# A change to a kernel

A Trainium2 kernel in raw Bass. Each change is traced through the code before it is run; then its result is given, and at the end why.

## The inputs

From the reference program:

~~~python
kernel_name = 'mk_flamingo_gated_d4_seqx_r4_d1a5c8'
~~~

The reference program's inputs, by name, type and shape:

~~~text
x: float32 [2, 1024, 256]
ctx_1024: float32 [2, 64, 256]
fside_BxS2_0: float32 [2, 64]
mask_BxSxS2_ik1: int32 [2, 1024, 64]
g_xattn: float32 [4]
g_ffn: float32 [4]
L0_xattn_Wq: float32 [256, 256]
L0_xattn_Wk: float32 [256, 256]
L0_xattn_Wv: float32 [256, 256]
L0_xattn_Wo: float32 [256, 256]
L0_ffn_Wg: float32 [8, 256]
L0_ffn_W1: float32 [8, 256, 1024]
L0_ffn_b1: float32 [8, 1024]
L0_ffn_W2: float32 [8, 1024, 256]
L0_ffn_b2: float32 [8, 256]
L1_xattn_Wq: float32 [256, 256]
L1_xattn_Wk: float32 [256, 256]
L1_xattn_Wv: float32 [256, 256]
L1_xattn_Wo: float32 [256, 256]
L1_ffn_ln1_w: float32 [256]
L1_ffn_ln2_w: float32 [256]
L1_ffn_Wq: float32 [256, 256]
L1_ffn_bq: float32 [256]
L1_ffn_Wk: float32 [256, 64]
L1_ffn_bk: float32 [64]
L1_ffn_Wv: float32 [256, 64]
L1_ffn_bv: float32 [64]
L1_ffn_qn_w: float32 [16]
L1_ffn_kn_w: float32 [16]
L1_ffn_Wg: float32 [16, 16]
L1_ffn_bg: float32 [16]
L1_ffn_Wo: float32 [256, 256]
L1_ffn_bo: float32 [256]
L1_ffn_Wr: float32 [256, 8]
L1_ffn_br: float32 [8]
L1_ffn_W1: float32 [8, 256, 1024]
L1_ffn_b1: float32 [8, 1024]
L1_ffn_W2: float32 [8, 512, 256]
L1_ffn_b2: float32 [8, 256]
L2_xattn_Wq: float32 [256, 256]
L2_xattn_bq: float32 [256]
L2_xattn_Wk: float32 [256, 256]
L2_xattn_bk: float32 [256]
L2_xattn_Wv: float32 [256, 256]
L2_xattn_bv: float32 [256]
L2_ffn_weight_q: int8 [256, 256]
L2_ffn_weight_scale: float32 [256]
L2_ffn_bias: float32 [256]
L3_xattn_ln_media_w: float32 [256]
L3_xattn_ln_media_b: float32 [256]
L3_xattn_ln_lat_w: float32 [256]
L3_xattn_ln_lat_b: float32 [256]
L3_xattn_Wq: float32 [256, 512]
L3_xattn_Wk: float32 [256, 512]
L3_xattn_Wv: float32 [256, 512]
L3_xattn_Wout: float32 [512, 256]
L3_ffn_gate_w: float32 [16, 256]
L3_ffn_w1: float32 [16, 128, 256]
L3_ffn_w2: float32 [16, 256, 128]
L3_ffn_sfc1: float32 [512, 256]
L3_ffn_sfc2: float32 [512, 256]
L3_ffn_sfc3: float32 [256, 512]
~~~

## The kernel

This version passes the check below. Parts that the changes do not touch are left out, as marked.

~~~python
from contextlib import ExitStack
import numpy as np
import concourse.bass as bass
from concourse import mybir
ALU = mybir.AluOpType
ACT = mybir.ActivationFunctionType
AX = mybir.AxisListType
F32 = mybir.dt.float32
F32R = mybir.dt.float32r
BF16 = mybir.dt.bfloat16
I32 = mybir.dt.int32
U32 = mybir.dt.uint32
I8 = mybir.dt.int8
NT = 16
CAP = 538
NB1, NB3 = 23, 47
RXA = 34 * 128
# ... lines 18 to 20 left out
SML = {}
# ... lines 22 to 37 left out
        self.sem, self.n = sem, 0
def settle(e, own, ins):
    own.n += 1
    ins.then_inc(own.sem, 1)
    e.wait_ge(own.sem, own.n)
# ... lines 43 to 55 left out
def build(nc, d, out):
    with ExitStack() as ctx:
# ... lines 58 to 60 left out
        psum = ctx.enter_context(nc.psum_tensor("psum", [128, 8, 512], F32))
        def sem(name):
            return ctx.enter_context(nc.semaphore(name))
        def sems(name, n):
            return [sem(f"{name}{i}") for i in range(n)]
# ... lines 66 to 68 left out
        xb0, yb0 = dram("xb0", RXA), dram("yb0", 8 * CAP)
        xb1, yb1 = dram("xb1", NB1 * 128), dram("yb1", NB1 * 128)
        xb3, yb3 = dram("xb3", NB3 * 128), dram("yb3", NB3 * 128)
        def view(off, *dims, mem=arena):
            n = int(np.prod(dims))
            v = mem[:, off:off + n]
            if len(dims) == 1:
                return v
            names = "abcdef"[:len(dims)]
            return v.rearrange(f"p ({' '.join(names)}) -> p {' '.join(names)}",
                               **{k: s for k, s in zip(names, dims)})
# ... lines 80 to 82 left out
        XN = view(4096, NT, 256)
        oXT, oAW, oW, oR, oC = 8192, 12288, 16384, 32768, 49152
        XT = view(oXT, 2, 2048)
        oS = oC + NCST
        cst = lambda n: view(oC + CST[n][0], CST[n][1])
        sml = lambda n: view(oS + SML[n][0], SML[n][1])
# ... lines 89 to 105 left out
        xn = lambda t: XN[:, t, :]
# ... lines 107 to 112 left out
        s_x, s_bn, s_rs, s_xn = sem("x_tile"), sem("bn_stats"), sem("rstd"), sem("xn_tile")
        s_tp, s_xt = sem("turned"), sem("xt_cols")
        def mm(e, o, l, r, start, stop):
            return e.matmul(o, l, r, start=start, stop=stop, skip_group_check=True)
# ... lines 117 to 119 left out
        def pool_rstd(e, n, t, eps=1e-5, scale=1.0):
            e.wait_ge(s_bn, n)
            settle(e, pool, e.tensor_scalar(VE[:, t:t + 1], MV[:, t, 1:2], scale, eps, ALU.mult, ALU.add))
            e.tensor_tensor(RS[:, t:t + 1], VE[:, t:t + 1], cst("nhalf")[:, 0:1], ALU.pow).then_inc(s_rs, 1)
        def dve_norm(e, n, t, src=xs):
            e.wait_ge(s_rs, n)
            e.tensor_scalar(xn(t), src(t), MV[:, t, 0:1], RS[:, t:t + 1], ALU.subtract, ALU.mult).then_inc(s_xn, 1)
# ... lines 127 to 133 left out
        def pe_turn(e, r, i, need, src=xn):
            pt = psum[:, 6 + i % 2, :].rearrange("p (t k q) -> p t k q", t=2, k=2)
            e.wait_ge(*need)
            if i >= 2:
                e.wait_ge(s_xt, 8 * r + r // 7 + i - 1)
            for t in range(2):
                for k in range(2):
                    m = e.transpose(pt[:, t, k, :], src(2 * i + t)[:, 128 * k:128 * k + 128], ident)
            m.then_inc(s_tp, 1)
        def act_turn(e, r, i, cols=None):
            pt = psum[:, 6 + i % 2, :].rearrange("p (t k q) -> p t k q", t=2, k=2)
            ov = XT[:, :, 256 * i:256 * i + 256].rearrange("p k (t q) -> p t k q", t=2)
            e.wait_ge(s_tp, 8 * r + r // 7 + i + 1)
            if cols is None:
                e.activation(ov, pt, ACT.Copy).then_inc(s_xt, 1)
            else:
                for k in range(2):
                    m = e.activation(ov[:, :, k, :], pt[:, :, k, :], ACT.Identity, bias=cols[1][:, k:k + 1],
                                     scale=cols[0][:, k:k + 1])
                m.then_inc(s_xt, 1)
# ... lines 154 to 199 left out
        VP = view(oR + 6144, 2, 8, 34)
# ... lines 201 to 205 left out
        ON = view(oXT, 2, 256)
# ... lines 207 to 221 left out
        s_pv, s_on, s_to, s_ot, s_wo = sem("values"), sem("o_normed"), sem("o_turned"), sem("o_kept"), sem("o_prod")
# ... lines 223 to 277 left out
        def dve_heads(e, L):
# ... lines 279 to 294 left out
            for h in range(2):
                for b in range(2):
                    ov = (VP if L else VP0)[64 * h:64 * h + 64, b, :, 16 * h:16 * h + 16]
# ... lines 298 to 304 left out
        def dve_normalise(e, L, t, bank):
# ... lines 306 to 309 left out
            ov = ON[:, t % 2, :].rearrange("p (q h c) -> p q h c", q=8, h=2)
# ... lines 311 to 430 left out
        def pe_xattn(e, L):
            pe_heads(e, L)
            B = 16 * L
            for i in range(NT + 5):
# ... lines 435 to 458 left out
                if 0 <= t < NT:
                    e.wait_ge(s_ea, 16 * (L - 1) + t + 1)
                    e.wait_ge(s_ed, 16 * (L - 1) + t + 1)
                    if t:
                        e.wait_ge(s_on, PVB[L] + t)
# ... lines 464 to 466 left out
        def act_xattn(e, L):
            act_heads(e, L)
            for i in range(NT + 4):
                t = i - 2
                if 0 <= t < NT:
# ... lines 472 to 474 left out
                    e.activation(EV[:, t % 2, 0:4, :], psum[:, 4, :].rearrange("p (q n) -> p q n", q=4),
                                 ACT.Copy).then_inc(s_ea, 1)
# ... lines 477 to 485 left out
        def dve_xattn(e, L):
# ... lines 487 to 490 left out
            for i in range(NT + 5):
# ... lines 492 to 516 left out
                if 0 <= t < NT:
                    dve_normalise(e, L, t, 6)
                    if L == 2:
                        e.wait_ge(s_on, PVB[L] + t + 1)
                        e.scalar_tensor_tensor(out=xs(t), in0=ON[:, t % 2, :], scalar=TG[:, L:L + 1], in1=xs(t),
                                               op0=ALU.mult, op1=ALU.add).then_inc(s_x, 1)
                        dve_next_norm(e, 2 * L + 1, t)
        def pool_xattn(e, L):
            pool_heads(e, L)
            lag = 5 if L == 1 else 3
            for i in range(1, NT + lag):
# ... lines 528 to 532 left out
                t = i - lag
                if 0 <= t < NT:
# ... lines 535 to 541 stand in the diff
            for k in range(2):
                m = mm(e, PL[:, t, :], XT[:, k, 128 * t:128 * t + 128], w[:, E * k:E * k + E], k == 0, k == 1)
            if t == NT - 1:
                m.then_inc(s_lg, 1)
        def pe_turn_logits(e, r, need, src, w, E):
            PL = psum[:, 0, 0:NT * E].rearrange("p (t e) -> p t e", t=NT)
            for i in range(9):
                if i < 8:
                    pe_turn(e, r, i, need(i), src)
                if i:
                    pe_logits(e, r, 2 * i - 2, PL, w, E)
                    pe_logits(e, r, 2 * i - 1, PL, w, E)
# ... lines 554 to 601 left out
        def dve_pick(e, OH, add, E, KT, o, dst):
# ... lines 603 to 606 left out
                settle(e, dve, e.tensor_tensor(TMP, TMP, OH, ALU.mult))
            else:
                settle(e, dve, e.tensor_tensor(TMP, R, OH, ALU.mult))
            settle(e, dve, e.tensor_reduce(dst, TMP.rearrange("p e k -> p k e"), AX.X, ALU.add))
        def pool_scatter(e, n, buf, src, idx, cols, bound):
            for c in range(cols):
                e.indirect_dma_start(
                    buf, bass.IndirectOffsetOnAxis(idx[:, c:c + 1], 0), src(c % NT), None,
                    bounds_check=bound, oob_is_err=False).then_inc(s_sct[n], 16)
        def pool_gather(e, buf, idx, col, dst, s):
            e.indirect_dma_start(dst, None, buf, bass.IndirectOffsetOnAxis(idx[:, col:col + 1], 0)).then_inc(s_gth[s], 16)
# ... lines 618 to 623 left out
        f0_IS, f0_IG = view(o + 16328, 32).bitcast(U32), f0_IDF[:, 0, :].bitcast(U32)
        W1P, W2P = rview(oW + 8192, 2, 2, 1024), rview(oW + 12288, 2, 8, 256)
        XP, HP = rview(oXT, 2, 2, CAP + 2), rview(o + 4160, 2, 8, CAP + 2)
        f0_B2, f0_Y = view(oXT + 2160, 2, 256), view(oXT + 2672, 3, 256)
        f0_Xg, f0_HF = view(o + 1600, 2, 5, 256), view(o + 12800, 2, CAP + 2)
# ... lines 629 to 634 left out
        s_f0b = sems("b2_in", 2)
        def raw_w1(x, k):
            return view(oW + 4096 * (x % 2), 2, 1024)[:, k]
        def raw_w2(x, h):
            return view(oW + 4096 * (x % 2) + 2048, 2, 1024)[:, h]
        def parts_w2(h):
            return tuple(w[:, 4 * h:4 * h + 4].rearrange("p f n -> p (f n)") for w in (W2P[:, 0], W2P[:, 1]))
        def act_hi(e, dst, src, sig):
            e.activation(dst, src, ACT.Copy).then_inc(sig, 1)
# ... lines 644 to 736 left out
        def act_ffn0(e):
# ... lines 738 to 749 left out
            for x in range(8):
                for f in range(8):
# ... lines 752 to 755 left out
                    e.activation(hf.rearrange("p (c n) -> p c n", c=2), psum[:, bk:bk + 2, 0:270], ACT.Gelu,
                                 bias=sml("b1c")[:, 8 * x + f:8 * x + f + 1]).then_inc(s_gelu, 1)
                    if f % 2 == 0:
# ... lines 759 to 761 left out
                        e.activation(HP[:, 0, f, :], hf, ACT.Copy).then_inc(s_ha, 1)
# ... lines 763 to 767 left out
        def dve_ffn0(e):
            PL = psum[:, 0, 0:128].rearrange("p (t e) -> p t e", t=NT)
# ... lines 770 to 786 left out
            e.tensor_copy(f0_IG, POS).then_inc(s_slot, 1)
# ... lines 788 to 796 left out
            e.wait_ge(s_slot, 1)
# ... lines 798 to 831 left out
            for t in range(NT):
                for k in range(2):
                    s = (2 * t + k) % 8
                    e.wait_ge(s_gth[s], 16 * (t // 4 + 1))
# ... lines 836 to 839 left out
                m.then_inc(s_x, 1)
                dve_next_norm(e, 2, t)
        def pool_ffn0(e):
            e.wait_ge(s_slot, 1)
            e.wait_ge(s_zero, N_ZERO)
            pool_scatter(e, 0, xb0, xn, f0_IS, 32, 8 * CAP - 1)
            for s in range(3):
                e.wait_ge(s_rout[s], 16 * len(range(s, 40, 3)))
            e.wait_ge(s_dn, 40)
            for t in range(NT + 3):
                if t < NT:
                    if t >= 4:
                        e.wait_ge(s_x, 16 + t - 3)
                    for k in range(2):
                        pool_gather(e, yb0, f0_IG, NT * k + t, f0_G[:, (2 * t + k) % 8, :], (2 * t + k) % 8)
                if t >= 3:
                    pool_rstd(e, 32 + t - 2, t - 3)
        def sp_ffn0(e):
            def load_w(x):
                e.wait_ge(s_w1d, 2 * (x - 1))
                e.wait_ge(s_w2d, 2 * (x - 1))
                e.dma_start(view(oW + 4096 * (x % 2), 4096), d["w0"][x]).then_inc(s_w0[x % 2], 16)
            def load_rows(x):
                if x >= 2:
                    e.wait_ge(s_tu, 3 * (x - 1))
                e.dma_start(f0_Xg[:, x % 2, 0:4, :], xb0[CAP * x:CAP * x + 512, :].rearrange(
                    "(a p) n -> p a n", p=128)).then_inc(s_rin[x % 2], 16)
                e.dma_start(f0_Xg[0:26, x % 2, 4, :], xb0[CAP * x + 512:CAP * x + CAP, :]).then_inc(s_rin[x % 2], 16)
# ... lines 868 to 873 left out
            e.wait_ge(s_sct[0], 16 * 32)
# ... lines 875 to 879 left out
            for x in range(8):
# ... lines 881 to 884 left out
                for a in range(5):
                    n = 128 if a < 4 else 26
                    e.wait_ge(s_yd, 5 * x + a + 1)
                    e.dma_start(yb0[CAP * x + 128 * a:CAP * x + 128 * a + n, :], f0_Y[0:n, ny % 3, :]).then_inc(
# ... lines 889 to 893 left out
            e.dma_start(view(oAW, 2048), d["aw"][2]).then_inc(s_aw[0], 16)
# ... lines 895 to 916 left out
        H2 = view(o + 8192, NT, 256)
# ... lines 918 to 921 left out
        f1_Lg, f1_SLOT, f1_SLI = view(f1_w + 256, NT, 8), view(f1_w + 2460, 16), view(f1_w + 2476, 16).bitcast(U32)
# ... lines 923 to 935 left out
        s_bin, s_wm, s_bh = sem("bias_in"), sem("moe_w_in"), sem("bias_parts")
# ... lines 937 to 940 left out
        def sp_ffn1(e):
            e.wait_ge(s_x, 48)
# ... lines 943 to 1204 left out
        def dve_ffn1(e):
# ... lines 1206 to 1306 left out
            for g in range(4):
                for t in range(4 * g, 4 * g + 4):
                    e.wait_ge(s_wo1, t + 1)
                    e.tensor_tensor(xn(t), psum[:, 2 + t % 4, 0:256], xn(t), ALU.add).then_inc(s_xa, 1)
                e.wait_ge(s_rs2, g + 2)
                for t in range(4 * g, 4 * g + 4):
                    e.tensor_scalar(H2[:, t, :], xn(t), RS2[:, t:t + 1], None, ALU.mult).then_inc(s_h2, 1)
# ... lines 1314 to 1319 left out
            PL = psum[:, 0, 0:128].rearrange("p (t e) -> p t e", t=NT)
# ... lines 1321 to 1328 left out
            e.sem_inc(s_slot, 1)
            e.sem_inc(s_er, 1)
            e.wait_ge(s_sct[1], 16 * 16)
# ... lines 1332 to 1344 left out
        def pool_ffn1(e):
            e.wait_ge(s_x, 48)
            settle(e, pool, e.memset(view(o + 10752, 1104), 0.0))
            e.memset(VX[:, :, :, 16:17], 1.0).then_inc(s_vx, 2)
            e.wait_ge(s_xn, 64)
# ... lines 1350 to 1354 left out
            rstd2(slice(0, NT), 1.0)
# ... lines 1356 to 1378 left out
            for g in range(4):
                for t in range(4 * g, 4 * g + 4):
                    e.wait_ge(s_xa, t + 1)
                    e.tensor_tensor(xn(t), xn(t), sml("bob"), ALU.add).then_inc(s_xb, 1)
                e.wait_ge(s_sm, 4 * g + 4)
                rstd2(slice(4 * g, 4 * g + 4), 1.0 / 256)
            e.wait_ge(s_slot, 2)
            e.wait_ge(s_h2, NT)
            pool_scatter(e, 1, xb1, lambda t: H2[:, t, :], f1_SLI, 16, NB1 * 128 - 1)
        q0 = oW + 8192
        m_G, m_AM = view(oW + 4096, 8, 256), view(oW + 6144, 512).bitcast(BF16).rearrange("p (t l) -> p t l", t=NT)
        m_MI, m_ON = view(oW + 6656, 1024).bitcast(I32), view(oW + 7680, 2, 256)
        m_W8, m_WB = view(q0, 128).bitcast(I32), view(q0 + 128, 2, 128).bitcast(BF16)
        m_AMX, m_XSC, m_INV, NMAG = view(q0 + 512, NT), view(q0 + 528, NT), view(q0 + 544, NT), view(q0 + 560, 1)
# ... lines 1393 to 1396 left out
        m_CN = view(oW + 14848, 256)
# ... lines 1398 to 1405 left out
        def sp_mid(e):
            e.wait_ge(s_bu, 2 * NB1)
# ... lines 1408 to 1410 left out
            e.dma_start(view(oW, 4096), d["w3a"]).then_inc(s_w3, 16)
        def dve_combine1(e, t):
            s = t % 8
            e.wait_ge(s_gth[s], 64 + 16 * (t // 8 + 1))
            settle(e, dve, e.tensor_tensor(m_G[:, s, :], m_G[:, s, :], xn(t), ALU.add))
            e.scalar_tensor_tensor(out=xs(t), in0=m_G[:, s, :], scalar=TG[:, 5:6], in1=xs(t), op0=ALU.mult,
                                   op1=ALU.add).then_inc(s_x, 1)
            e.wait_ge(s_x, 48 + t + 1)
            dve_stats(e, t)
        def dve_mid(e):
            e.wait_ge(s_bu, 2 * NB1)
# ... lines 1422 to 1429 left out
            e.tensor_scalar(m_CN, m_CN, MV[:, 15, 0:1], RS[:, 15:16], ALU.subtract, ALU.mult).then_inc(s_xn, 1)
# ... lines 1431 to 1438 left out
            for i in range(NT + 8):
                t = i - 6
                if 0 <= t < NT:
                    e.wait_ge(s_qbi, t + 1)
                    e.tensor_tensor(xs(t), m_V[:, t % 3, :], xs(t), ALU.add).then_inc(s_x, 1)
                    e.wait_ge(s_x, 64 + after8(t))
# ... lines 1445 to 1449 left out
                if 0 <= t < NT:
                    e.wait_ge(s_qm, t + 1)
                    if t >= 3:
                        e.wait_ge(s_x, 64 + after8(t - 3))
# ... lines 1454 to 1456 left out
                if 0 <= t < NT:
                    dve_norm(e, 81 + after2(t), t)
                    e.wait_ge(s_xn, 81 + after2(t))
# ... lines 1460 to 1464 left out
                    e.tensor_scalar(m_Q1[:, t % 3, :], xn(t), m_INV[:, t:t + 1], MAG, ALU.mult, ALU.add).then_inc(s_q1, 1)
                t = i - 3
                if 0 <= t < NT:
# ... lines 1468 to 1471 left out
                    e.tensor_tensor(m_ON[:, t % 2, :].rearrange("p (q h c) -> p q h c", q=8, h=2),
                                    pv[:, :, 0:32].rearrange("p q (h c) -> p q h c", h=2), bc(rc, 3, 16),
                                    ALU.mult).then_inc(s_on, 1)
                    e.wait_ge(s_on, PVB[2] + t + 1)
                    e.scalar_tensor_tensor(out=xs(t), in0=m_ON[:, t % 2, :], scalar=TG[:, 2:3], in1=xs(t), op0=ALU.mult,
                                           op1=ALU.add).then_inc(s_x, 1)
                    e.wait_ge(s_x, 64 + after2(t))
# ... lines 1479 to 1534 left out
        def act_turn6(e, i):
            pt = psum[:, 7, :].rearrange("p (t k q) -> p t k q", t=2, k=2)
            ov = XT[:, :, 256 * i:256 * i + 256].rearrange("p k (t q) -> p t k q", t=2)
# ... lines 1538 to 1541 left out
            m.then_inc(s_xt, 1)
        def pe_mid(e):
# ... lines 1544 to 1546 left out
            e.wait_ge(s_xt, 48)
            for i in range(NT + 9):
# ... lines 1549 to 1573 left out
                if 0 <= t < NT:
                    e.wait_ge(s_ea, 16 + t + 1)
                    if t:
                        e.wait_ge(s_on, PVB[2] + t)
# ... lines 1578 to 1591 left out
                if i == 17:
                    e.wait_ge(s_w3, 16)
                    e.wait_ge(s_xt, 52)
# ... lines 1595 to 1597 left out
        def act_mid(e):
            act_heads(e, 2)
            e.wait_ge(s_mk, 2)
            for i in range(NT + 9):
                t = i
                if t < NT:
# ... lines 1604 to 1606 left out
                    e.activation(SXA[:, t % 2, :], psum[:, 0:2, :].rearrange("p a n -> p (a n)"), ACT.Copy).then_inc(s_scp, 1)
# ... lines 1608 to 1614 left out
                if 0 <= t < NT:
# ... lines 1616 to 1618 left out
                    e.activation(EV[:, t % 2].rearrange("p q n -> p (q n)"), psum[:, 2:4, :].rearrange("p a n -> p (a n)"),
                                 ACT.Copy).then_inc(s_ea, 1)
                t = i - 4
                if 0 <= t < NT:
# ... lines 1623 to 1629 left out
                    e.activation(m_QTT[:, t % 3].rearrange("p k n -> p (k n)"), psum[:, 5, 0:128].bitcast(BF16),
                                 ACT.Copy).then_inc(s_qk, 1)
# ... lines 1632 to 1635 left out
        x3_WQ, x3_WK, x3_WV = view(oW, 2, 512), view(oW + 1024, 2, 512), view(oW + 2048, 2, 512)
        x3_WO, x3_CN, x3_CT = view(oW + 3072, 4, 256), m_CN, view(oCTX, 2, 128)
        x3_K1, x3_K2 = rview(o, 2, 2, 1088), rview(oW + 4096, 2, 2, 1088)
# ... lines 1639 to 1649 stand in the diff
        def side3(G, j):
            n = G // 2
            if j == 1 and G:
                return ("s", G - 1, 0)
            if j == 2 and G + 2 < 16:
# ... lines 1655 to 1662 stand in the diff
        SIDE3 = FIRST3 + [side3(G, j) for G in range(16) for j in range(9) if side3(G, j)] + [("s", 15, 0), ("o", 15, 0),
# ... lines 1664 to 1670 stand in the diff
        def block3(G):
            return G // 8, G // 2 % 4, G % 2
        def tiles3(G, i):
            t = 8 * (G // 8) + 4 * (G % 2) + 2 * i
            return t, t + 1
        def high3(a):
            return slice(64 * a, 64 * a + 64)
        def keys3(c):
            return slice(512 * c, 512 * c + 512 if c < 2 else 1088)
        def pe_side3(e, s):
            kind, a, c = s
            bk, was = SIDE3_BANK[s], SIDE3_WAS[s]
            if was is not None:
                if was[0] == "o":
                    e.wait_ge(s_x, 96 + tiles3(was[1], was[2])[1] + 1)
                else:
                    if was[0] in "kqm":
# ... lines 1688 to 1693 stand in the diff
            if kind == "k":
                n = 512 if c < 2 else 64
                for k in range(2):
                    m = mm(e, psum[:, bk, 0:n], x3_WK[:, k, 128 * p:128 * p + 128], src[:, k, :], k == 0, k == 1)
            elif kind == "v":
                for x in range(4 if c < 2 else 1):
                    for k in range(2):
                        m = mm(e, psum[0:rows, bk, 128 * x:128 * x + 128], src[:, k, rows * x:rows * x + rows],
                               x3_WV[:, k, 128 * p:128 * p + 128], k == 0, k == 1)
            elif kind == "q":
                b, p, h = block3(a)
                for k in range(2):
                    m = mm(e, psum[:, bk, :], x3_WQ[:, k, 128 * p:128 * p + 128],
                           XT[:, k, 1024 * b + 512 * h:1024 * b + 512 * h + 512], k == 0, k == 1)
            elif kind == "m":
                e.wait_ge(s_mx, 48 + a + 1)
                for t in range(4):
                    m = mm(e, psum[0:65, bk, 128 * t:128 * t + 128], x3_NM[:, t, :], ident, True, True)
            elif kind == "s":
                e.wait_ge(s_pa, 8 * a + 8)
                for x in range(2):
                    m = mm(e, psum[64 * x:64 * x + 64, bk, :], ones[:, 0:64], x3_AC[:, a % 2, x, :], True, True)
            else:
# ... lines 1717 to 1723 stand in the diff
            kind, a, c = s
            if kind == "o":
                return
            bk = SIDE3_BANK[s]
            e.wait_ge(s_mi, SIDE3_AT[s] + 1)
            if kind == "k":
                for x in range(2):
                    e.activation(x3_K1[high3(x), a % 2, x, keys3(c)], psum[high3(x), bk, 0:512 if c < 2 else 64],
                                 ACT.Copy).then_inc(s_mo, 1)
                for x in range(2):
                    e.wait_ge(s_mo, SIDE3_KEPT[s] - 3 + x)
                    e.activation(x3_K1[high3(1 - x), a % 2, x, keys3(c)], x3_K1[high3(x), a % 2, x, keys3(c)],
                                 ACT.Copy).then_inc(s_mo, 1)
            elif kind == "v":
                if c < 2:
                    m = e.activation(x3_VF[:, a % 2, 4 * c:4 * c + 4, :].rearrange("p x n -> p (x n)"), psum[:, bk, :],
                                     ACT.Copy)
                else:
                    m = e.activation(x3_VF[0:64, a % 2, 8, :], psum[0:64, bk, 0:128], ACT.Copy)
                m.then_inc(s_mo, 1)
            elif kind == "q":
                for x in range(2):
                    e.activation(x3_Q1[high3(x), a % 3, x, :], psum[high3(x), bk, :], ACT.Copy).then_inc(s_mo, 1)
                for x in range(2):
                    e.wait_ge(s_mo, SIDE3_KEPT[s] - 3 + x)
                    e.activation(x3_Q2[high3(x), a % 3, x, :], x3_Q1[high3(x), a % 3, x, :], ACT.Copy).then_inc(s_mo, 1)
            elif kind == "m":
# ... lines 1751 to 1757 stand in the diff
            bk = SIDE3_BANK[s]
            if kind in "kq":
                for x in range(2):
                    r = high3(x)
                    e.wait_ge(s_mo, SIDE3_KEPT[s] - 3 + x)
# ... lines 1763 to 1771 left out
            elif kind == "o":
                e.wait_ge(s_mi, SIDE3_AT[s] + 1)
                for y, t in enumerate(tiles3(a, c)):
                    e.scalar_tensor_tensor(out=xs(t), in0=psum[:, bk, 256 * y:256 * y + 256], scalar=TG[:, 3:4], in1=xs(t),
                                           op0=ALU.mult, op1=ALU.add).then_inc(s_x, 1)
                for t in tiles3(a, c):
                    e.wait_ge(s_x, 96 + t + 1)
# ... lines 1779 to 1788 left out
        def pe_rough3(e, G, i):
            n, (bk, at) = G // 2, rough3(G, i)
            if at % 17 == 0:
                e.wait_ge(s_lo3, SIDE3_LOW["q", G, 0])
                e.wait_ge(s_mo, SIDE3_KEPT["k", n, 1 if G == 0 else 2])
# ... lines 1794 to 1799 left out
            if i == 0:
                if G == 0:
                    e.wait_ge(s_mo, SIDE3_KEPT["k", 0, 2])
# ... lines 1803 to 1826 left out
        def pe_scores3(e, G, j):
# ... lines 1828 to 1833 left out
            if j == 0:
                e.wait_ge(s_mo, SIDE3_KEPT["m", G, 0])
                e.wait_ge(s_lo3, SIDE3_LOW["m", G, 0])
            for a in range(2):
                r = slice(0, 65 if a == 0 else 128)
                m = mm(e, psum[0:rows, 2 * (g % 2) + a, :], x3_K2[r, n % 2, a, kt], x3_Q2[r, G % 3, a, :], False, True)
            m.then_inc(s_sc, 1)
        def pe_values3(e, G, j):
            n, g, rows = G // 2, 9 * G + j, 128 if j < 8 else 64
            e.wait_ge(s_ex, 48 + g + 1)
            if j == 0 and G:
                e.wait_ge(s_oc, G)
# ... lines 1846 to 1856 left out
            e.activation(x3_P[0:rows, g % 4].rearrange("p a n -> p (a n)"),
                         psum[0:rows, bk:bk + 2, :].rearrange("p a n -> p (a n)"), ACT.Exp, scale=0.125).then_inc(s_ex, 1)
# ... lines 1859 to 1876 stand in the diff
            e.wait_ge(s_ex, 48 + g + 1)
            if j == 1:
# ... lines 1879 to 1885 left out
        def sp_xattn3(e):
            e.wait_ge(s_xt, 57)
# ... lines 1888 to 1894 stand in the diff
            for k in range(2):
                m = e.transpose(psum[:, 5, 128 * k:128 * k + 128], x3_CN[:, 128 * k:128 * k + 128], ident)
            m.then_inc(s_tp, 1)
            e.wait_ge(s_xt, 57)
            pe_side3(e, FIRST3[6])
            pe_side3(e, FIRST3[7])
            for r in rough_order3(0):
                pe_rough3(e, 0, r)
            pe_side3(e, FIRST3[8])
            e.wait_ge(s_mo, SIDE3_KEPT[FIRST3[7]])
            e.wait_ge(s_lo3, SIDE3_LOW[FIRST3[7]])
            e.wait_ge(s_one, 1)
            for G in range(16):
                for j in range(9):
# ... lines 1909 to 1915 left out
                    if side3(G, j):
                        pe_side3(e, side3(G, j))
# ... lines 1918 to 1927 stand in the diff
                m = e.activation(x3_CT[:, k, :], psum[:, 5, 128 * k:128 * k + 128], ACT.Identity,
                                 bias=sml("mbc")[:, k:k + 1], scale=sml("mwc")[:, k:k + 1])
            m.then_inc(s_xt, 1)
            for s in FIRST3[6:]:
                act_side3(e, s)
            for G in range(16):
                for j in range(9):
                    act_weigh3(e, G, j)
                    if j == 1 and G:
# ... lines 1937 to 1944 stand in the diff
            for i, r in enumerate(rough_order3(0)):
                dve_rough3(e, 0, r)
# ... lines 1947 to 1950 left out
            for G in range(16):
                for j in range(9):
# ... lines 1953 to 1956 left out
                    if side3(G, j):
                        dve_side3(e, side3(G, j))
# ... lines 1959 to 1968 stand in the diff
            e.wait_ge(s_x, 96)
            e.wait_ge(s_xt, 57)
            for n in range(2):
                settle(e, pool, e.tensor_scalar(x3_K2[0:64, n, 1, :], bc(ones[0:64, 0], 1, 1088), 0.0, None, ALU.mult))
                settle(e, pool, e.tensor_copy(x3_K2[64:65, n, 0, :], bc(ones[64:65, 0], 1, 1088)))
                settle(e, pool, e.tensor_copy(x3_K2[0:1, n, 1, :], bc(ones[0:1, 0], 1, 1088)))
# ... lines 1975 to 1987 stand in the diff
        f3_HS = view(o, 4, 2048)
        f3_w = o + 8192
        f3_Lg, f3_W12 = view(f3_w + 3200, NT, 16), view(f3_w + 3456, 2, NT)
        f3_GW = view(oT + 378, 16)
        f3_SLOT, f3_SLI = view(f3_w + 3488, 32), view(f3_w + 3520, 32).bitcast(U32)
        f3_S1 = view(f3_w + 3600, 2, 512)
        f3_q = f3_w + 4624
        f3_XG, f3_XGT, f3_H = view(f3_q, 4, 256), view(f3_q + 1024, 3, 2, 128), view(f3_q + 1792, 2, 128)
# ... lines 1996 to 2008 stand in the diff
                if j + 4 < NB3:
# ... lines 2010 to 2014 left out
        def pe_shared(e, c):
            for f in range(4):
                n = 4 * c + f
                b1 = 2 * (n % 2) + 2
                e.wait_ge(s_xt, 57 + 2 * c + 2)
# ... lines 2020 to 2053 left out
            for t in range(4 * c, 4 * c + 4):
                dve_shared_down(e, t)
# ... lines 2056 to 2069 stand in the diff
            e.wait_ge(s_er, 2)
            for c in range(2):
# ... lines 2072 to 2079 left out
            def up(j):
# ... lines 2081 to 2084 left out
                for k in range(2):
                    m = mm(e, psum[:, 2 + j % 2, 0:128], f3_XGT[:, j % 3, k, :],
                           f3_W1[:, bass.ds(regs[j], 1), k, :].rearrange("p e n -> p (e n)"), k == 0, k == 1)
# ... lines 2088 to 2093 left out
            def down(j):
                e.wait_ge(s_ba, 23 + j + 1)
                e.wait_ge(s_bo, 23 + j - 1) if j >= 2 else e.wait_ge(s_yd, 48)
                mm(e, psum[:, 6 + j % 2, 0:256], f3_HTT[:, j % 2, :],
                   f3_W2[:, bass.ds(regs[j], 1), :].rearrange("p e n -> p (e n)"), True, True).then_inc(s_bd, 1)
            regs = {}
# ... lines 2100 to 2106 stand in the diff
                if j + 2 < NB3:
                    turn(j + 2)
                if 1 <= j <= NB3:
# ... lines 2110 to 2112 left out
            e.wait_ge(s_bh_, 23 + NB3)
            e.wait_ge(s_ba, 23 + NB3)
            e.wait_ge(s_bo, 23 + NB3)
# ... lines 2116 to 2123 stand in the diff
                act_shared(e, c)
            def keep(j):
# ... lines 2126 to 2128 left out
                e.activation(f3_XGT[:, j % 3, :, :].rearrange("p k n -> p (k n)"), psum[:, j % 2, 0:256],
                             ACT.Copy).then_inc(s_bx, 1)
            keep(0)
            keep(1)
            for j in range(NB3 + 2):
                if j < NB3:
# ... lines 2135 to 2138 left out
                if j + 2 < NB3:
                    keep(j + 2)
                if j >= 2:
# ... lines 2142 to 2144 left out
                        e.wait_ge(s_rout[y % 3], ROUT3[y % 3] + 16 * (y // 3))
                    e.activation(f3_Y[:, y % 3, :], psum[:, 6 + y % 2, 0:256], ACT.Copy).then_inc(s_bo, 1)
# ... lines 2147 to 2158 stand in the diff
            e.wait_ge(s_ge, 3)
            settle(e, dve, e.tensor_scalar(f3_W12[:, 0, :], f3_GW, 1.0, None, ALU.add))
            settle(e, dve, e.reciprocal(f3_W12[:, 0, :], f3_W12[:, 0, :]))
            settle(e, dve, e.tensor_scalar(f3_W12[:, 0, :], f3_W12[:, 0, :], TG[:, 7:8], None, ALU.mult))
            e.tensor_tensor(f3_W12[:, 1, :], f3_W12[:, 0, :], f3_GW, ALU.mult)
            V1 = dve_blocks(e, 2, 16, NB3, f3_w)
            e.sem_inc(s_er, 1)
            e.wait_ge(s_rk, 3)
            dve_pick(e, OH, V1, 16, 32, f3_w, f3_SLOT)
            settle(e, dve, e.tensor_copy(f3_SLI, f3_SLOT))
            e.sem_inc(s_slot, 1)
            for c in range(2):
                dve_shared(e, c)
            for j in range(NB3 + 1):
                if j < NB3:
# ... lines 2174 to 2192 left out
            for t in range(12, NT):
                dve_experts(e, t)
# ... lines 2195 to 2209 stand in the diff
            for t in range(NT):
                if STAGES == 8:
                    e.wait_ge(s_fx, t + 1)
                else:
                    e.wait_ge(s_x, 16 * (STAGES - 1) + t + 1)
# ... lines 2215 to 2401 left out
~~~

## The check

Each version is built for the chip and then run in the instruction-level simulator with its race detector on. The run must end, and the outputs must be finite and agree with the reference within bounds. A version can fail by a data race, a semaphore race, a deadlock, NaN or inf, wrong values, a read of memory that it has not written, or a refusal by the build. The simulator fills memory that was never written with NaN and refuses most reads of bytes that still belong to an earlier tile. The race detector takes semaphore waits and drains, with what follows from them, as order. Queue order serves between TensorE's matmuls and transposes, except in the row-tile case below; on another engine it does not order a compute instruction's write after an earlier compute instruction's read, whatever the distance. It also counts as data races, when nothing orders them, two engines on one PSUM bank and 32-partition quadrant, reads included; two matmuls from different row tiles of one tiling mode into one bank and quadrant; and two Pool instructions in which different Q7 cores both read or both write the same 16 partitions, the cores being counted from each operand's start partition. A wait on an engine's compute instruction covers its earlier compute instructions. Most reads of SBUF or PSUM bytes last written under another tensor's name are refused, padding included.

## Change 1, to the kernel above

~~~diff
--- before.py
+++ after.py
@@ -535,7 +535,7 @@
                     pool_rstd(e, 16 * (2 * L + 1) + t + 1, t)
         s_lg, s_gx, s_ge = sem("logits"), sem("gate_args"), sem("gate_exps")
         s_scan, s_rk, s_tot = sem("scanned"), sem("ranks"), sem("totals")
-        s_slot, s_er, s_sct = sem("slots"), sem("block_experts"), sems("scattered", 3)
+        s_slot, s_er, s_sct = sem("slots"), sem("block_experts"), sems("scattered", 2)
         s_gth = sems("gathered", 8)
         def pe_logits(e, r, t, PL, w, E):
             e.wait_ge(s_xt, 8 * r + r // 7 + t // 2 + 1)
@@ -1639,11 +1639,13 @@
         x3_Q1, x3_Q2 = rview(o + 4352, 3, 2, 512), rview(oAW, 3, 2, 512)
         x3_VF, x3_P, x3_AC = view(o + 7424, 2, 9, 128), view(o + 9728, 4, 2, 512), view(o + 13824, 2, 2, 512)
         x3_MX, x3_M1, x3_NM = view(o + 15872, 4, 2, 3), view(o + 15896, 4, 2), view(o + 15904, 4, 65)
-        x3_SM, x3_RC, x3_OE = view(oAW + 3072, 512), view(oAW + 3584, 512), view(4096, 4, 1024)
+        x3_SM, x3_RC = view(oAW + 3072, 512), view(oAW + 3584, 512)
+        x3_OE = [view(oW + 8448 + 1024 * p, 1024) for p in range(3)] + [view(oW + 15360, 1024)]
         s_mi, s_mo, s_lo3 = sem("side_made"), sem("side_kept"), sem("low_parts")
         s_one = sem("ones_rows")
         s_am, s_ar = sem("rough_scores"), sem("rough_maxima")
         s_pa, s_oc = sem("keys_summed"), sem("values_kept")
+        s_rc3 = sem("divisors_made")
         FIRST3 = [("k", 0, 0), ("k", 0, 1), ("q", 0, 0), ("v", 0, 0), ("v", 0, 1), ("q", 1, 0), ("k", 0, 2), ("v", 0, 2),
                   ("m", 0, 0)]
         FIRST_BANK3 = (0, 1, 2, 3, 0, 1, 7, 4, 7)
@@ -1655,8 +1657,8 @@
                 return ("q", G + 2, 0)
             if 3 <= j <= 5 and n + 1 < 8:
                 return ("v" if G % 2 else "k", n + 1, j - 3)
-            if 6 <= j <= 7 and G >= 7 and (G - 1) // 2 % 4 == 3:
-                return ("o", G - 1, j - 6)
+            if 6 <= j <= 7 and G in (8, 9, 15):
+                return ("o", G - 1 if G == 15 else G - 2, j - 6)
             if j == 8 and G + 1 < 16:
                 return ("m", G + 1, 0)
             return None
@@ -1664,7 +1666,7 @@
                                                                                                ("o", 15, 1)]
         SIDE3_AT = {s: i for i, s in enumerate(SIDE3)}
         SIDE3_BANK = {s: FIRST_BANK3[i] if i < 9 else 7 for i, s in enumerate(SIDE3)}
-        SIDE3_BANK["o", 15, 1] = 5
+        SIDE3_BANK["o", 15, 0], SIDE3_BANK["o", 15, 1] = 0, 1
         SIDE3_WAS = {s: next((x for x in SIDE3[:i][::-1] if SIDE3_BANK[x] == SIDE3_BANK[s]), None) for i, s in enumerate(SIDE3)}
         SIDE3_KEPT = {s: sum({"k": 4, "q": 4, "o": 0}.get(x[0], 1) for x in SIDE3[:i + 1]) for i, s in enumerate(SIDE3)}
         SIDE3_LOW = {s: sum({"k": 2, "q": 2, "m": 1}.get(x[0], 0) for x in SIDE3[:i + 1]) for i, s in enumerate(SIDE3)}
@@ -1688,6 +1690,8 @@
                         e.wait_ge(s_lo3, SIDE3_LOW[was])
                     if was[0] in "vms":
                         e.wait_ge(s_mo, SIDE3_KEPT[was])
+            if s == ("o", 14, 0):
+                e.wait_ge(s_xt, 61)
             if kind in "kv":
                 b, p, rows = a // 4, a % 4, 128 if c < 2 else 64
                 src = XT[:, :, 1024 * b + 512 * c:1024 * b + 512 * c + 512] if c < 2 else x3_CT[:, :, 64 * b:64 * b + 64]
@@ -1717,7 +1721,7 @@
                 e.wait_ge(s_on, 40 + a + 1 + (c if a == 15 else 0))
                 for y, t in enumerate(tiles3(a, c)):
                     for p in range(4):
-                        m = mm(e, psum[:, bk, 256 * y:256 * y + 256], x3_OE[:, p, 128 * (t % 8):128 * (t % 8) + 128],
+                        m = mm(e, psum[:, bk, 256 * y:256 * y + 256], x3_OE[p][:, 128 * (t % 8):128 * (t % 8) + 128],
                                x3_WO[:, p, :], p == 0, p == 3)
             m.then_inc(s_mi, 1)
         def act_side3(e, s):
@@ -1751,7 +1755,7 @@
                 e.activation(x3_Q2[0:64, a % 3, 1, :], psum[0:64, bk, :], ACT.Copy).then_inc(s_mo, 1)
             else:
                 if a:
-                    e.wait_ge(s_on, 40 + a)
+                    e.wait_ge(s_rc3, 4 * a)
                 e.activation(x3_SM, psum[:, bk, :], ACT.Copy).then_inc(s_mo, 1)
         def dve_side3(e, s):
             kind, a, c = s
@@ -1859,18 +1863,31 @@
         def act_values3(e, G):
             b, p, h = block3(G)
             e.wait_ge(s_pv, 40 + 9 * G + 9)
-            e.activation(x3_OE[:, p, 512 * h:512 * h + 512], psum[:, 4, :], ACT.Copy).then_inc(s_oc, 1)
-        def dve_divide3(e, G, i):
-            b, p, h = block3(G)
+            e.activation(x3_OE[p][:, 512 * h:512 * h + 512], psum[:, 4, :], ACT.Copy).then_inc(s_oc, 1)
+        def quarters3(G, j):
+            if G == 15:
+                return [0, 1] if j == 2 else [2] if j == 3 else [3] if j == 4 else []
+            if G % 2:
+                return [j - 3] if 3 <= j <= 6 else []
+            return [0] if j == 5 else [1, 2] if j == 6 else [3] if j == 7 else []
+        def dve_divisors3(e, G, i):
             if i == 0:
                 e.wait_ge(s_mo, SIDE3_KEPT["s", G, 0])
-            m = e.reciprocal(x3_RC[:, 128 * i:128 * i + 128], x3_SM[:, 128 * i:128 * i + 128])
-            if i == 3 or (G, i) == (15, 1):
-                c = slice(0, 512) if G < 15 else slice(128 * i - 128, 128 * i + 128)
-                settle(e, dve, m)
-                e.wait_ge(s_oc, G + 1)
-                ov = x3_OE[:, p, 512 * h + c.start:512 * h + c.stop]
-                e.tensor_tensor(ov, ov, x3_RC[:, c], ALU.mult).then_inc(s_on, 1)
+                if G:
+                    e.wait_ge(s_on, 40 + G)
+            e.reciprocal(x3_RC[:, 128 * i:128 * i + 128], x3_SM[:, 128 * i:128 * i + 128]).then_inc(s_rc3, 1)
+        def pool_divide3(e, G):
+            b, p, h = block3(G)
+            e.wait_ge(s_rc3, 4 * G + 4)
+            e.wait_ge(s_oc, G + 1)
+            ov = x3_OE[p][:, 512 * h:512 * h + 512]
+            e.tensor_tensor(ov, ov, x3_RC, ALU.mult).then_inc(s_on, 1)
+        def dve_divide3(e, G, c):
+            b, p, h = block3(G)
+            e.wait_ge(s_rc3, 4 * G + c.stop // 128)
+            e.wait_ge(s_oc, G + 1)
+            ov = x3_OE[p][:, 512 * h + c.start:512 * h + c.stop]
+            e.tensor_tensor(ov, ov, x3_RC[:, c], ALU.mult).then_inc(s_on, 1)
         def pool_sum3(e, G, j):
             g, rows = 9 * G + j, 128 if j < 8 else 64
             ac = x3_AC[0:rows, G % 2]
@@ -1888,7 +1905,18 @@
             e.wait_ge(s_x, 96)
             e.dma_start(view(oW + 12288, 3072), d["w3b"][:, 8192:8192 + 3072]).then_inc(s_w3, 16)
             e.wait_ge(s_sc, 48 + 144)
-            e.dma_start(view(oW + 4096, 8192), d["w3b"][:, 0:8192]).then_inc(s_wm, 16)
+            e.dma_start(view(oW + 4096, 4096), d["w3b"][:, 0:4096]).then_inc(s_wm, 16)
+            e.wait_ge(s_x, 112)
+            e.dma_start(view(oW + 8192, 4096), d["w3b"][:, 4096:8192]).then_inc(s_wm, 16)
+        PL3 = psum[:, 5, 0:256].rearrange("p (t e) -> p t e", t=NT)
+        def pe_next3(e, i):
+            if i in (1, 5):
+                e.wait_ge(s_mo, SIDE3_KEPT["s", 14 if i == 1 else 15, 0])
+            if i < 8:
+                pe_turn(e, 7, i, (s_xn, 113 + 2 * i + 2))
+            if i:
+                pe_logits(e, 7, 2 * i - 2, PL3, sml("wg3"), 16)
+                pe_logits(e, 7, 2 * i - 1, PL3, sml("wg3"), 16)
         def pe_xattn3(e):
             e.wait_ge(s_xn, 65)
             e.wait_ge(s_x, 96)
@@ -1918,10 +1946,17 @@
                     if j < 8 and G + 1 < 16:
                         for i in rough_step3(j):
                             pe_rough3(e, G + 1, i)
+                    if G == 15 and 2 <= j <= 5:
+                        pe_next3(e, j - 2)
             pe_values3(e, 15, 7)
             pe_values3(e, 15, 8)
-            for s in SIDE3[-3:]:
-                pe_side3(e, s)
+            pe_next3(e, 4)
+            pe_side3(e, SIDE3[-3])
+            pe_next3(e, 5)
+            pe_side3(e, SIDE3[-2])
+            pe_side3(e, SIDE3[-1])
+            for i in range(6, 9):
+                pe_next3(e, i)
         def act_xattn3(e):
             e.wait_ge(s_tp, 57)
             for k in range(2):
@@ -1937,8 +1972,13 @@
                         act_values3(e, G - 1)
                     if side3(G, j):
                         act_side3(e, side3(G, j))
+                    if G == 15 and 2 <= j <= 5:
+                        act_turn(e, 7, j - 2)
             act_values3(e, 15)
+            act_turn(e, 7, 4)
             act_side3(e, SIDE3[-3])
+            for i in range(5, 8):
+                act_turn(e, 7, i)
         def dve_xattn3(e):
             e.wait_ge(s_x, 96)
             e.memset(x3_NM, 0.0)
@@ -1959,10 +1999,19 @@
                     if j < 8 and G + 1 < 16:
                         for i in rough_step3(j):
                             dve_rough3(e, G + 1, i)
-                    if 2 <= j <= 5 and G:
-                        dve_divide3(e, G - 1, j - 2)
-            for i in range(4):
-                dve_divide3(e, 15, i)
+                    if G:
+                        for i in quarters3(G, j):
+                            dve_divisors3(e, G - 1, i)
+                    if (G, j) == (15, 4):
+                        dve_divide3(e, 14, slice(0, 512))
+                    if G in (9, 11) and 2 <= j <= 5:
+                        dve_norm(e, 113 + 2 * (G - 9) + j - 1, 2 * (G - 9) + j - 2)
+            for t in range(8, 12):
+                dve_norm(e, 113 + t + 1, t)
+            for i in range(2):
+                dve_divisors3(e, 15, 2 * i)
+                dve_divisors3(e, 15, 2 * i + 1)
+                dve_divide3(e, 15, slice(256 * i, 256 * i + 256))
             for s in SIDE3[-2:]:
                 dve_side3(e, s)
         def pool_xattn3(e):
@@ -1975,13 +2024,18 @@
             e.sem_inc(s_one, 1)
             for G in range(16):
                 for j in range(1, 9):
+                    if (G, j) == (15, 8):
+                        for t in tiles3(14, 0):
+                            pool_rstd(e, 113 + t + 1, t)
                     pool_sum3(e, G, j)
-                if G in (7, 8, 15):
+                    if 1 <= G < 15 and j == 7:
+                        pool_divide3(e, G - 1)
+                if G in (8, 9):
                     for i in range(2):
-                        for t in tiles3(G - 1, i):
+                        for t in tiles3(G - 2, i):
                             pool_rstd(e, 113 + t + 1, t)
-            for i in range(2):
-                for t in tiles3(15, i):
+            for a, i in ((14, 1), (15, 0), (15, 1)):
+                for t in tiles3(a, i):
                     pool_rstd(e, 113 + t + 1, t)
         f3_W1, f3_W2 = view(oW + 4096, 16, 2, 128), view(oW + 8192, 16, 256)
         f3_F1, f3_F2, f3_F3 = view(oW + 12288, 2, 512), view(oW + 13312, 2, 512), view(oW + 14336, 4, 256)
@@ -1996,13 +2050,15 @@
         f3_HTT, f3_Y, f3_SGM = view(f3_q + 2048, 2, 128), view(f3_q + 2304, 3, 256), view(f3_q + 3072, 2, 128)
         f3_G = view(oW + 4096, 32, 256)
         s_sg, s_hs = sem("shared_gate"), sem("shared_h")
+        GTH3 = (224,) * 4 + (96,) * 4
         RIN3, ROUT3 = (320, 304, 0, 0), (416, 384, 208)
         def sp_ffn3(e):
             def load(j):
                 if j >= 4:
                     e.wait_ge(s_bt, 23 + j - 3)
                 e.dma_start(f3_XG[:, j % 4, :], xb3[128 * j:128 * j + 128, :]).then_inc(s_rin[j % 4], 16)
-            e.wait_ge(s_sct[2], 16 * 32)
+            for s in range(4):
+                e.wait_ge(s_gth[s], GTH3[s])
             for j in range(4):
                 load(j)
             for j in range(NB3 + 2):
@@ -2056,14 +2112,13 @@
         def dve_experts(e, t):
             e.wait_ge(s_yd, 40 + t + 1)
             for k in range(2):
-                e.wait_ge(s_gth[(2 * t + k) % 8], 96 + 16 * (t // 4 + 1))
+                e.wait_ge(s_gth[(2 * t + k) % 8], GTH3[(2 * t + k) % 8] + 16 * (t // 4 + 1))
                 m = e.scalar_tensor_tensor(out=xs(t), in0=f3_G[:, 2 * t + k, :], scalar=f3_W12[:, k, t:t + 1], in1=xs(t),
                                            op0=ALU.mult, op1=ALU.add)
                 if k == 0:
                     settle(e, dve, m)
             m.then_inc(s_fx, 1)
         def pe_ffn3(e):
-            pe_turn_logits(e, 7, lambda i: (s_xn, 113 + 2 * i + 2), xn, sml("wg3"), 16)
             pe_ranks(e, 3, 16, 32, f3_w)
             pe_totals(e, 16, 32, f3_w)
             e.wait_ge(s_w3, 32)
@@ -2100,7 +2155,7 @@
             e.wait_ge(s_hs, 8)
             turn(0)
             turn(1)
-            e.wait_ge(s_wm, 192)
+            e.wait_ge(s_wm, 208)
             for j in range(NB3 + 2):
                 if j < NB3:
                     up(j)
@@ -2116,8 +2171,6 @@
             for c in range(2, 4):
                 pe_shared(e, c)
         def act_ffn3(e):
-            for i in range(8):
-                act_turn(e, 7, i)
             e.wait_ge(s_gx, 3)
             e.activation(f3_GW, f3_GW, ACT.Exp).then_inc(s_ge, 1)
             for c in range(2):
@@ -2147,12 +2200,10 @@
             for c in range(2, 4):
                 act_shared(e, c)
         def dve_ffn3(e):
-            e.wait_ge(s_x, 112)
-            for t in range(NT):
+            for t in range(12, NT):
                 dve_norm(e, 113 + t + 1, t)
-            PL = psum[:, 0, 0:256].rearrange("p (t e) -> p t e", t=NT)
             e.wait_ge(s_lg, 3)
-            settle(e, dve, e.tensor_copy(f3_Lg, PL))
+            settle(e, dve, e.tensor_copy(f3_Lg, PL3))
             OH, M_, MI = dve_top(e, f3_Lg, 16, 2, f3_w)
             e.tensor_tensor(f3_GW, M_[:, 1, :], M_[:, 0, :], ALU.subtract).then_inc(s_gx, 1)
             dve_scan(e, OH, 16, 32, f3_w)
@@ -2195,15 +2246,21 @@
         def pool_ffn3(e):
             e.wait_ge(s_slot, 3)
             e.wait_ge(s_xn, 113 + NT)
-            pool_scatter(e, 2, xb3, xn, f3_SLI, 32, NB3 * 128 - 1)
+            for c in range(32):
+                if c >= 4:
+                    e.wait_ge(s_gth[c % 4], 96 + 16 * (c // 4))
+                e.indirect_dma_start(
+                    xb3, bass.IndirectOffsetOnAxis(f3_SLI[:, c:c + 1], 0), xn(c % NT), None,
+                    bounds_check=NB3 * 128 - 1, oob_is_err=False).then_inc(s_gth[c % 4], 16)
             e.wait_ge(s_bu, 46 + NB3)
             e.wait_ge(s_bd, 23 + NB3)
             for s in range(3):
                 e.wait_ge(s_rout[s], ROUT3[s] + 16 * len(range(s, NB3, 3)))
             for t in range(NT):
                 for k in range(2):
-                    if t >= 4:
-                        e.wait_ge(s_gth[(2 * t + k) % 8], 96 + 16 * (t // 4))
+                    n = 2 * t + k - 4
+                    if n >= 0:
+                        e.wait_ge(s_gth[n % 8], GTH3[n % 8] + 16 * (n // 8 + 1))
                     pool_gather(e, yb3, f3_SLI, NT * k + t, f3_G[:, 2 * t + k, :], (2 * t + k) % 8)
         s_out = sem("out")
         def sp_end(e):
~~~

### Trace

1. The diff, in order.
- `s_sct` goes from 3 semaphores to 2.
- `x3_OE` leaves the XN bytes and becomes four 1024-word pieces in oW. `s_rc3` is added.
- `side3`: the "o" items move to G = 8, 9 and 15. `o15` goes to banks 0 and 1.
- `pe_side3`: `("o",14,0)` waits `s_xt` 61. `OE[p]` is indexed as a list.
- `act_side3`: the SM overwrite waits on `s_rc3`.
- Division splits into `dve_divisors3`, `pool_divide3` and `dve_divide3`.
- `sp_xattn3`: the w3b load splits in two. `pe_next3` puts the turn and logits of round 7 inside attention (banks 5, 6, 7).
- The PE, ACT, DVE and Pool loops are rescheduled.
- FFN3: the scatter moves onto `s_gth[0..3]` with `GTH3`, `s_wm` goes from 192 to 208, and the old turns are removed.

2. Semaphore array. The printed uses of `s_sct` are indices 0 and 1; index 2 is gone from both SP and Pool. One is removed and `s_rc3` is added, so the count is unchanged.

3. Space for OE. K2 is `rview(oW + 4096, 2, 2, 1088)`, 4352 words, ending at oW+8448. OE[0..2] occupy oW+8448..11520 and OE[3] oW+15360..16384, which ends at oR. The early w3b load fills oW+12288..15360. Nothing overlaps. Are stale mid-phase readers (q0 = oW+8192) still active when ACT first writes OE[0]? `act_values3(0)` waits on `s_pv`. The values come after PE waits for `s_x` 96 and `s_one`, the latter raised by Pool after its mid work, so the printed engines are past that phase.

4. Reuse of OE by batch 1. G=8 rewrites OE[0] columns 0..511. Its readers are `o6` (tiles 0..3), now issued at (8,6) and (8,7). `pe_values3(15,7)` and `(15,8)` are issued after the loop, so values lag by two steps and values(8,8) issue at about (9,1), after `o6`. ACT waits `s_pv` 40+72+9, which covers earlier PE instructions. `o7` reads columns 512..1023 at (9,6) and (9,7); values(9) are kept at (10,1). Both close.

5. Division, middle trip G=8. `act_side3(s7)` at (8,1) waits `s_rc3` 28, so all quarters of block 6 have been read before SM is overwritten. DVE makes quarter 0 at j=5, quarters 1 and 2 at j=6, and quarter 3 at j=7. Quarter 0 waits `s_mo` for s7 and `s_on` 47, meaning `pool_divide3(6)` has read RC. Pool at j=7 waits `s_rc3` 32 and `s_oc` 8, multiplies, and raises `s_on` to 48. `o7` at (9,6) needs 40+7+1 = 48, which agrees.

6. Could increments of `s_on` from Pool and DVE race? Pool raises 41..54 (blocks 0 to 13, the last at (14,7)). DVE raises 55 in `dve_divide3(14)`. Before that `dve_divisors3(14,0)` waits `s_on` 54. Block 15 waits 55, then gives 56 and 57; `o15` needs 56 and 57. Same-engine reads of RC wait `s_rc3` 60, 62 and 64. No ambiguity.

7. Deadlock through Pool's wait at j=7? It needs DVE's (G,7). DVE there needs rough scores and side items of (G,7) from PE. Those rest on exps and sums Pool has already done, since `pool_sum3(G,7)` precedes the divide. At (G,1) ACT's wait on `s_rc3` needs DVE only up to (G-1,7). No cycle.

8. Early norms. Pool makes rstd of tiles 0..3 after G=8 and of 4..7 after G=9. At G=9, j=2 DVE waits 113+0+1 for t=0; at G=11, j=5 it waits 113+4+4 = 121 for t=7. Indices agree. XN holds no OE now, and DVE has since waited on later increments of its own (`s_x` 96+t+1), which covers its earlier reads of XN.

9. `pe_next3` and PSUM at G=15.
- Turn 0 (j=2) uses bank 6; turn 1 uses bank 7 after `s_mo` of s14.
- Turn 2 waits `s_xt` 58; turn 3 waits 59.
- Logits for i wait `s_xt` 57+i, which is `act_turn(i-1)`.
- `("o",14,0)` at j=6 waits 61, so `act_turn` 0..3 have emptied bank 7. `("o",14,1)` waits `s_x` 106.

Can DVE still be reading rough scores in banks 5 or 6? The rough lines are partly left out, but rough work for G=15 finishes inside G=14, and item m15 waits `s_mx` 64, which comes from those maxima. Bank 5 logits run start/stop pairs per tile in sequence; as the Trainium skill says, a start clears bits and not data, so finished tiles survive.

10. XT overwrite. The last q read is q15 at (13,2), and the last k and v items are issued by (13,5). ACT writes XT after `s_tp` 58 from later PE work. That is ordered.

11. Tail order.
- PE turn 4 waits tiles 8 and 9. Pool's rstd for them stands before `pool_sum3(15,8)` and needs only DVE's (15,6).
- DVE then norms 8..11; tiles 10 and 11 follow Pool's last sum.
- s15 uses bank 7 after `s_x` 108. ACT does turn 4, then s15. Turn 5 waits `s_mo` of s15.
- `o15` writes banks 0 and 1. Their last scores are g=142, whose exp is covered by `pe_values3(15,7)` waiting `s_ex` 191. g=143 uses banks 2 and 3.
- Turns 6 and 7 wait `s_xt` 62 and 63, and tiles 12..15 from `dve_ffn3`.

Is there a loop between DVE's `divisors3(15)` and ACT's s15? ACT needs turn 4, PE needs norms 8 and 9, and DVE has done those earlier. None.

12. Weight load. The first half goes to oW+4096..8192 after the last scores (`s_sc` 192). The second, 8192..12288, would destroy OE[0..2] but waits `s_x` 112, when every "o" product has been consumed. The total is one DMA more: 192+16 = 208, matching PE's wait. Both may be in flight, but the printed wait needs their full sum, so the Trainium skill's warning on partial counts of a shared DMA semaphore does not bite.

13. Scatter on `s_gth[0..3]`. The base is 96. Eight scatters each give 96+128 = 224. Scatter c waits 96+16·(c//4), so one is in flight per semaphore. SP waits 224 on all four. Gathers come after `s_bu`, hence after SP's loads. Gather m waits for gather m-4: m=12 waits n=8, `s_gth[0]` at 224+32 = 256, correct. DVE uses the same GTH3 base plus 16·(t//4+1). Consistent.

14. Removed code. The turns removed from `pe_ffn3` and `act_ffn3` appear in attention, eight each. `s_lg` rises once at t=15 to 3. `pe_shared` uses banks 2 to 5 for its up products after the ranks, which need DVE's scan after its copy of `PL3`. The bank that `pe_ranks` uses is left out; DVE's reads of banks 0 and 1 precede its scan in any case.

15. Operands. Pool's divide touches SBUF only (OE and RC), equal 512 widths and 128 partitions. Legal.

16. No fault was found. The riskiest new access is `o14` in bank 7 between transposes, closed by `e.wait_ge(s_xt, 61)`; next is the second weight load over OE, closed by `e.wait_ge(s_x, 112)`. Residual doubt lies in left-out lines of the mid phase and the rough scores. The forecast is a pass.

Verdict before the run: it passes the check (chance of passing: 83 in 100).

### Result

The version passed the check. It also gave the right result on a Trainium2 chip.

## Why change 1 passed

A near version failed with a semaphore race:

~~~text
SemaphoreRace: Pool (I-22820) waits for semaphore $161 scattered2 >= 16, which can be met by Pool (I-22808) (incremented it to 16) and also by Pool (I-22817) (incremented it to 64): on hardware the wait may pass after either.
~~~

From that version to this one (the hunks that bear on the fault; 3 others are left out):

~~~diff
--- before.py
+++ after.py
@@ -536,5 +536,5 @@
         s_lg, s_gx, s_ge = sem("logits"), sem("gate_args"), sem("gate_exps")
         s_scan, s_rk, s_tot = sem("scanned"), sem("ranks"), sem("totals")
-        s_slot, s_er, s_sct = sem("slots"), sem("block_experts"), sems("scattered", 3)
+        s_slot, s_er, s_sct = sem("slots"), sem("block_experts"), sems("scattered", 2)
         s_gth = sems("gathered", 8)
         def pe_logits(e, r, t, PL, w, E):
@@ -2051,4 +2051,5 @@
         f3_G = view(oW + 4096, 32, 256)
         s_sg, s_hs = sem("shared_gate"), sem("shared_h")
+        GTH3 = (224,) * 4 + (96,) * 4
         RIN3, ROUT3 = (320, 304, 0, 0), (416, 384, 208)
         def sp_ffn3(e):
@@ -2057,5 +2058,6 @@
                     e.wait_ge(s_bt, 23 + j - 3)
                 e.dma_start(f3_XG[:, j % 4, :], xb3[128 * j:128 * j + 128, :]).then_inc(s_rin[j % 4], 16)
-            e.wait_ge(s_sct[2], 16 * 32)
+            for s in range(4):
+                e.wait_ge(s_gth[s], GTH3[s])
             for j in range(4):
                 load(j)
@@ -2111,5 +2113,5 @@
             e.wait_ge(s_yd, 40 + t + 1)
             for k in range(2):
-                e.wait_ge(s_gth[(2 * t + k) % 8], 96 + 16 * (t // 4 + 1))
+                e.wait_ge(s_gth[(2 * t + k) % 8], GTH3[(2 * t + k) % 8] + 16 * (t // 4 + 1))
                 m = e.scalar_tensor_tensor(out=xs(t), in0=f3_G[:, 2 * t + k, :], scalar=f3_W12[:, k, t:t + 1], in1=xs(t),
                                            op0=ALU.mult, op1=ALU.add)
@@ -2247,6 +2249,8 @@
             for c in range(32):
                 if c >= 4:
-                    e.wait_ge(s_sct[2], 16 * (c - 3))
-                pool_scatter(e, 2, xb3, xn, f3_SLI, [c], NB3 * 128 - 1)
+                    e.wait_ge(s_gth[c % 4], 96 + 16 * (c // 4))
+                e.indirect_dma_start(
+                    xb3, bass.IndirectOffsetOnAxis(f3_SLI[:, c:c + 1], 0), xn(c % NT), None,
+                    bounds_check=NB3 * 128 - 1, oob_is_err=False).then_inc(s_gth[c % 4], 16)
             e.wait_ge(s_bu, 46 + NB3)
             e.wait_ge(s_bd, 23 + NB3)
@@ -2257,5 +2261,5 @@
                     n = 2 * t + k - 4
                     if n >= 0:
-                        e.wait_ge(s_gth[n % 8], 96 + 16 * (n // 8 + 1))
+                        e.wait_ge(s_gth[n % 8], GTH3[n % 8] + 16 * (n // 8 + 1))
                     pool_gather(e, yb3, f3_SLI, NT * k + t, f3_G[:, 2 * t + k, :], (2 * t + k) % 8)
         s_out = sem("out")
~~~

The place most likely to break was the new throttle on the xb3 scatters. At c = 4 Pool must know that scatter 0 has finished while scatters 1 to 3 may still be in flight.

The near version put all 32 scatters on `s_sct[2]` and waited `16 * (c - 3)`. At c = 4 that is a wait for 16, and the message names `scattered2 >= 16`, met by one Pool increment that brought it to 16 and also by another that brought it to 64. Four DMAs were unordered among themselves on one semaphore, so the wait did not single out scatter 0. The message states this rule; the DMA page of the Trainium skill gives its hardware ground, that a shared semaphore can fill from a later DMA's early engine completions, and asks for one semaphore per in-flight slot.

This version uses `.then_inc(s_gth[c % 4], 16)` behind `e.wait_ge(s_gth[c % 4], 96 + 16 * (c // 4))`. At c = 4 the wait is for 112 on `s_gth[0]`, reached from 96 only through scatter 0. Eight scatters per semaphore give 96 + 128 = 224, which is `GTH3` for the first four. SP's load, the gathers and `dve_experts` all use that base.

The trace in hindsight. The forecast was right, and step 13 decided it: "one is in flight per semaphore". Its 224 and 256 recount correctly. Step 16 ranked bank 7 and the weight load as riskiest, while the near version broke at the scatter throttle.

Step 2 says: "One is removed and `s_rc3` is added, so the count is unchanged". The `before.py` side of change 1 has 3 `s_sct` semaphores and the other 2, so the total does match; the step stands.

Steps 3, 9 and 14 rested partly on left-out mid-phase, rough-score and rank lines; the pass settles those doubts for the simulator, and the stated chip run gave the right result.

To carry over. When a change lets several DMAs be in flight behind a throttle, check that each increment a wait does not count is ordered after that wait or after the increments it counts (at most one DMA outstanding per semaphore is enough), and that every later wait on a reused semaphore carries the new base count.
